# A change to a kernel

A Trainium2 kernel in raw Bass. Each change is traced through the code before it is run; then its result is given, and at the end why.

## The inputs

From the reference program:

~~~python
kernel_name = 'mk_flamingo_gated_d2_seqx_r8_daa9d4'
~~~

The reference program's inputs, by name, type and shape:

~~~text
x: float32 [16, 64, 256]
ctx_2048: float32 [16, 64, 256]
g_xattn: float32 [2]
g_ffn: float32 [2]
L0_xattn_ln_w: float32 [256]
L0_xattn_ln_b: float32 [256]
L0_xattn_wq: float32 [2048, 256]
L0_xattn_wq_scale: float32 []
L0_xattn_q_in_scale: float32 [256]
L0_xattn_wqx: float32 [2048, 256]
L0_xattn_wqx_scale: float32 []
L0_xattn_qx_in_scale: float32 [256]
L0_xattn_wk: float32 [1024, 256]
L0_xattn_wk_scale: float32 []
L0_xattn_k_in_scale: float32 [256]
L0_xattn_wv: float32 [1024, 256]
L0_xattn_wv_scale: float32 []
L0_xattn_v_in_scale: float32 [256]
L0_xattn_w_kv_x: float32 [2048, 256]
L0_xattn_qln_w: float32 [128]
L0_xattn_qln_b: float32 [128]
L0_xattn_kln_w: float32 [128]
L0_xattn_kln_b: float32 [128]
L0_xattn_qxln_w: float32 [128]
L0_xattn_qxln_b: float32 [128]
L0_xattn_kxln_w: float32 [128]
L0_xattn_kxln_b: float32 [128]
L0_xattn_wproj: float32 [256, 4096]
L0_xattn_proj_w_scale: float32 []
L0_xattn_proj_in_scale: float32 []
L0_xattn_proj_smooth: float32 [4096]
L0_ffn_router_w: float32 [32, 256]
L0_ffn_w_gate: float32 [32, 256, 96]
L0_ffn_w_up: float32 [32, 256, 96]
L0_ffn_w_down: float32 [32, 96, 256]
L1_xattn_gamma: float32 []
L1_ffn_gate_W_packed: int32 [2048, 128]
L1_ffn_gate_scales: float32 [2048, 8]
L1_ffn_up_W_packed: int32 [2048, 128]
L1_ffn_up_scales: float32 [2048, 8]
L1_ffn_down_W_packed: int32 [256, 1024]
L1_ffn_down_scales: float32 [256, 64]
~~~

## The kernel

This version passes the check below. Parts that the changes do not touch are left out, as marked.

~~~python
from contextlib import ExitStack
import numpy as np
import concourse.bass as bass
from concourse import mybir
ALU = mybir.AluOpType
ACT = mybir.ActivationFunctionType
AX = mybir.AxisListType
F32 = mybir.dt.float32
F32R = mybir.dt.float32r
BF16 = mybir.dt.bfloat16
U16 = mybir.dt.uint16
FP8 = mybir.dt.float8e4
I32 = mybir.dt.int32
P = 128
BATCH, SEQ, HID = 16, 64, 256
TOKENS = BATCH * SEQ
TILES = TOKENS // P
CH = HID // P
HEADS, GROUPS, HD = 16, 8, 128
HPG = HEADS // GROUPS
EPS = 1e-5
FP8_MAX = 448.0
V_LNW, V_LNB, V_IN, V_HLN, V_SMOOTH, V_SCALAR = 0, 2, 4, 12, 20, 52
S_WQ, S_WQX, S_WK, S_WV, S_PW, S_PI, S_GX0, S_GX1, S_GF0, S_GF1, S_GAMMA = range(V_SCALAR, V_SCALAR + 11)
N_VEC = V_SCALAR + 11
EXPERTS, EXPERT_ROWS = 32, 96
# ... lines 27 to 163 stand in the diff
        wt_hi = sb("wt_hi", [P, 2, CH, NB * P], F32R)
        wt_lo = sb("wt_lo", [P, 2, CH, NB * P], F32R)
        wp_hi = sb("wp_hi", [P, 2 * HPG, HID], F32R)
        wp_lo = sb("wp_lo", [P, 2 * HPG, HID], F32R)
        qT = sb("qT", [P, 2, BATCH, HPG, SEQ], F32)
        kT = sb("kT", [P, 2, TOKENS], F32)
        v_rows = sb("v_rows", [P, TILES, 2 * HD], F32)
        qn = sb("qn", [P, 2, 6, HD], F32)
        square = sb("square", [P, 6, HD], BF16)
        sumsq = sb("sumsq", [P, 2, 6], F32)
        rstd = sb("rstd6", [P, 2, 6], F32)
        mx = sb("mx", [P, 2, 8], F32)
# ... lines 176 to 186 stand in the diff
                 "out_ready", "out_added", "setup", "fin_step")
# ... lines 188 to 193 stand in the diff
            step(0, 0, 0, attend=False, output=False)
            step(0, 0, 1, output=False)
            with eng.Fori(1, GROUPS - 1, 2) as g:
                step(g, 1, 0)
# ... lines 198 to 203 left out
        def _(sp):
            def load_rows(g):
                if later(4 * g):
                    sp.wait_ge(s["wt_ready"], 4 * g)
                for j, name in enumerate(("wq", "wqx")):
                    src = a[name].rearrange("(g h d) i -> g d h i", h=HPG, d=HD)
                    sp.dma_start(w_rows[:, HPG * j:HPG * j + HPG, :], src[g]).then_inc(s["w_in"], 16)
                for j, (name, part) in enumerate((("wk", 0), ("w_kv_x", 0), ("w_kv_x", 1), ("wv", 0))):
                    src = a[name].rearrange("(r g d) i -> r g d i", g=GROUPS, d=HD)[part]
                    sp.dma_start(w_rows[:, 4 + j, :], src[g]).then_inc(s["w_in"], 16)
            def load_output_rows(g):
                if later(2 * g):
                    sp.wait_ge(s["wp_ready"], 2 * g)
# ... lines 217 to 222 stand in the diff
            with sp.Fori(1, GROUPS - 1) as g:
                load_output_rows(g)
                load_rows(g + 1)
            load_output_rows(GROUPS - 1)
        @block.tensor
        def _(pe):
            mm = nc.tensor.matmul
            def turn_weights(g, j, bank):
                if j == 0:
                    pe.wait_ge(s["w_in"], 96 * g + 96)
                c, half = divmod(j, 2)
                for b in range(4):
                    blk = 4 * half + b
                    last = mm(ps[:, bank, b * P:b * P + P], w_rows[:, blk, c * P:c * P + P],
                              centre[:] if blk < 6 else ident[:], start=True, stop=True)
                last.then_inc(s["wt_ready"], 1)
            def turn_output_weights(g, att, bank):
                if att == 0:
                    pe.wait_ge(s["wp_in"], 32 * g + 32)
# ... lines 242 to 245 left out
                last.then_inc(s["wp_ready"], 1)
# ... lines 247 to 302 left out
            def outputs(v, g):
                pe.wait_ge(s["catq_ready"], 2 * v + 2)
                pe.wait_ge(s["wp_lo_done"], 2 * g + 2)
# ... lines 306 to 314 left out
            def step(g, par, half, attend=True, output=True, more=True):
# ... lines 316 to 318 left out
                if half == 0:
                    pieces = [(lambda bank, j=j: turn_weights(g + 1, j, bank), "wt_lo_done", new + j + 1) for j in (0, 1, 2)]
                    pieces = pieces if more else [None, None, None]
                else:
# ... lines 323 to 328 stand in the diff
                if attend:
                    if half == 0:
                        pe.wait_ge(s["wp_lo_done"], 2 * g)
                    elif more:
                        pe.wait_ge(s["wt_lo_done"], new + 3)
# ... lines 334 to 336 left out
                if attend:
# ... lines 338 to 356 left out
                if attend:
# ... lines 358 to 360 left out
                if pieces[2]:
                    if attend:
                        pe.wait_ge(s["shifted"], 2 * u + 2)
                    pieces[2][0](S_BANK)
# ... lines 365 to 372 stand in the diff
            pe.wait_ge(s["wp_lo_done"], 2 * GROUPS)
            scores(u, 1, 0)
            scores(u, 1, 1)
            outputs(u - 1, GROUPS - 1)
# ... lines 377 to 384 left out
        def _(act):
            def weights_high(g, par, j, bank):
                c, half = divmod(j, 2)
                act.wait_ge(s["wt_ready"], 4 * g + j + 1)
                for col, n, scale in SCALED[half]:
                    dst = wt_hi[:, par, c, half * 512 + col:half * 512 + col + n]
                    src = ps[:, bank, col:col + n]
                    if scale is None:
                        last = nc.scalar.copy(dst, src)
                    else:
                        last = nc.scalar.activation(dst, src, ACT.Copy, scale=w_scale[:, scale + c:scale + c + 1])
                last.then_inc(s["wt_hi_done"], 1)
            def output_weights_high(g, j, bank):
                act.wait_ge(s["wp_ready"], 2 * g + j + 1)
                nc.scalar.copy(wp_hi[:, HPG * j:HPG * j + HPG, :].rearrange("p h o -> p (h o)"),
                               ps[:, bank, :]).then_inc(s["wp_hi_done"], 1)
            def squares(h, half, i):
# ... lines 402 to 407 left out
                for j in range(6):
                    bank = PROJ + 2 * (i % 2) + j // 4
                    last = nc.scalar.activation(square[:, j, :], ps[:, bank, (j % 4) * P:(j % 4) * P + P], ACT.Square,
                                                scale=float(HD) ** -0.5, accum_out=sumsq[:, i % 2, j:j + 1])
                last.then_inc(s["sq_done"], 1)
                nc.scalar.copy(v_rows[:, 4 * half + i, :], ps[:, PROJ + 2 * (i % 2) + 1, 256:512]).then_inc(s["v_copied"], 1)
            def keys(h, half, i):
                t = 4 * half + i
                act.wait_ge(s["tk_ready"], 4 * h + i + 1)
                for r in range(2):
                    last = nc.scalar.activation(kT[:, r, t * P:t * P + P], ps[:, PROJ + 2 * (i % 2) + 1, r * P:r * P + P],
                                                ACT.Identity, bias=vec[:, V_HLN + 5 + 2 * r:V_HLN + 6 + 2 * r],
                                                scale=vec[:, V_HLN + 4 + 2 * r:V_HLN + 5 + 2 * r])
                last.then_inc(s["tk_copied"], 1)
            def exponent(u, r):
                act.wait_ge(s["shifted"], 2 * u + r + 1)
                nc.scalar.activation(probs[:, r], probs[:, r], ACT.Exp, scale=float(HD) ** -0.5).then_inc(s["exp_done"], 1)
# ... lines 425 to 432 left out
            def step(g, par, half, attend=True, output=True, more=True):
# ... lines 434 to 450 left out
                if attend:
                    probs_out(u, 0)
                squares(h, half, 2)
                piece(1, PT_BANK)
                squares(h, half, 3)
                keys(h, half, 2)
                if attend:
# ... lines 458 to 465 stand in the diff
            exponent(u, 1)
            probs_out(u, 0)
# ... lines 468 to 473 stand in the diff
                pool.wait_ge(s["sq_done"], n + 1)
                if later(n - 1):
                    pool.wait_ge(s["normed"], n - 1)
                nc.gpsimd.tensor_tensor(rstd[:, i % 2, :], sumsq[:, i % 2, :], k.eps[:, 0:6], ALU.add
                                        ).then_inc(s["rstd_step"], 1)
                pool.wait_ge(s["rstd_step"], n + 1)
                nc.gpsimd.tensor_tensor(rstd[:, i % 2, :], rstd[:, i % 2, :], k.half_neg[:, 0:6], ALU.pow
                                        ).then_inc(s["rstd_ready"], 1)
            def normalise_probs(u, r):
                pool.wait_ge(s["rtotal_done"], 2 * u + r + 1)
                nc.gpsimd.tensor_tensor(probs[:, r], probs[:, r], total[:, r, :].unsqueeze(2).broadcast_to([P, 8, SEQ]),
                                        ALU.mult).then_inc(s["probs_ready"], 1)
            def step(g, par, half, attend=True, output=True, more=True):
                h = 2 * g + half
                rstd_of(h, 0)
                if attend:
                    normalise_probs(h - 1, 0)
                rstd_of(h, 1)
                if attend:
                    normalise_probs(h - 1, 1)
                rstd_of(h, 2)
                rstd_of(h, 3)
            all_steps(pool, step)
            u = 2 * GROUPS - 1
            normalise_probs(u, 0)
# ... lines 499 to 505 stand in the diff
                for col, n, scale in SCALED[half]:
                    cols = slice(half * 512 + col, half * 512 + col + n)
                    dst, high, src = wt_lo[:, par, c, cols], wt_hi[:, par, c, cols].bitcast(F32), ps[:, bank, col:col + n]
                    if scale is None:
                        last = nc.vector.tensor_tensor(dst, src, high, ALU.subtract)
                    else:
                        last = nc.vector.scalar_tensor_tensor(dst, src, w_scale[:, scale + c:scale + c + 1], high,
                                                              ALU.mult, ALU.subtract)
                last.then_inc(s["wt_lo_done"], 1)
            def output_weights_low(g, j, bank):
                dve.wait_ge(s["wp_hi_done"], 2 * g + j + 1)
                nc.vector.tensor_tensor(wp_lo[:, HPG * j:HPG * j + HPG, :].rearrange("p h o -> p (h o)"), ps[:, bank, :],
                                        wp_hi[:, HPG * j:HPG * j + HPG, :].rearrange("p h o -> p (h o)").bitcast(F32),
                                        ALU.subtract).then_inc(s["wp_lo_done"], 1)
            def normalise(h, i):
# ... lines 521 to 528 left out
                nc.vector.tensor_tensor(qn[:, i % 2, 4:6, :], ps[:, bank + 1, 0:256].rearrange("p (h d) -> p h d", h=2),
                                        rstd[:, i % 2, 4:6].unsqueeze(2).broadcast_to([P, 2, HD]), ALU.mult
                                        ).then_inc(s["normed"], 1)
# ... lines 532 to 540 left out
            def shift(u, r):
# ... lines 542 to 547 left out
                nc.vector.tensor_tensor(probs[:, r], scores, mx[:, r, :].unsqueeze(2).broadcast_to([P, 8, SEQ]),
                                        ALU.subtract).then_inc(s["shifted"], 1)
            def totals(u, r):
                dve.wait_ge(s["exp_done"], 2 * u + r + 1)
                nc.vector.tensor_reduce(total[:, r, :], probs[:, r], AX.X, ALU.add).then_inc(s["total_done"], 1)
                dve.wait_ge(s["total_done"], 2 * u + r + 1)
                nc.vector.reciprocal(total[:, r, :], total[:, r, :]).then_inc(s["rtotal_done"], 1)
# ... lines 555 to 565 left out
            def quantise(u, r):
# ... lines 567 to 570 left out
                def chain(ins):
                    steps[0] += 1
                    if steps[0] == 5:
                        ins.then_inc(s["catq_ready"], 1)
# ... lines 575 to 581 stand in the diff
                    rows = acc[:, 4 * half + 2 * j:4 * half + 2 * j + 2, :].rearrange("p t o -> p (t o)")
                    nc.vector.tensor_tensor(rows, rows, ps[:, CAT_BANK + j, :], ALU.add).then_inc(s["out_added"], 1)
            def step(g, par, half, attend=True, output=True, more=True):
                h = 2 * g + half
                u, ug = h - 1, (g if half else g - 1)
                def piece(n, bank):
                    if half == 0 or n == 0:
                        if more:
                            weights_low(g + 1, 1 - par, 3 * half + n, bank)
# ... lines 591 to 600 left out
                if attend:
                    shift(u, 1)
                normalise(h, 1)
                if attend:
                    totals(u, 1)
                piece(0, PT_BANK)
                if output:
                    add_outputs(u - 1, half)
                queries(h, half, 1)
# ... lines 610 to 626 stand in the diff
            totals(u, 0)
            quantise(u - 1, 1)
            shift(u, 1)
            totals(u, 1)
# ... lines 631 to 636 left out
            nc.vector.tensor_scalar(mx[:, 0, 0:1], vec[:, S_PW:S_PW + 1], vec[:, S_PI:S_PI + 1], k.gain[:, 0:1],
                                    ALU.mult, ALU.mult).then_inc(s["fin_step"], 1)
            dve.wait_ge(s["fin_step"], 2)
# ... lines 640 to 642 left out
def turn_normalised(nc, k, name, interleaved):
    x, ident, ps = k.x, k.ident, k.ps
    with ExitStack() as st:
        sb = lambda n, shape, dt: st.enter_context(nc.sbuf_tensor(name + n, shape, dt))
        sem = lambda n: st.enter_context(nc.semaphore(name + n))
        h = sb("h", [P, TILES, HID], F32)
        stats = sb("stats", [P, TILES, 6], F32)
        mv = sb("mv", [P, TILES, 2], F32)
        rstd = sb("rstd", [P, TILES], F32)
        stats_done, rstd_step, normed, turned, high = [sem(n) for n in ("stats_done", "rstd_step", "normed", "turned", "high")]
# ... lines 653 to 662 stand in the diff
                dve.wait_ge(high, j + 1)
                nc.vector.tensor_tensor(k.hT_lo[:, c, cols], ps[:, j, :], k.hT_hi[:, c, cols].bitcast(F32), ALU.subtract)
        @block.tensor
        def _(pe):
            pe.wait_ge(normed, TILES)
            for j in range(2 * CH):
                c, half = divmod(j, 2)
                for t in range(4):
                    rows = h[:, half * 4 + t, :]
                    src = rows.rearrange("p (j c) -> p c j", c=CH)[:, c, :] if interleaved else rows[:, c * P:c * P + P]
                    last = nc.tensor.transpose(ps[:, j, t * P:t * P + P], src, ident[:])
                last.then_inc(turned, 1)
        @block.scalar
        def _(act):
            for j in range(2 * CH):
                c, half = divmod(j, 2)
                act.wait_ge(turned, j + 1)
                nc.scalar.copy(k.hT_hi[:, c, half * 512:half * 512 + 512], ps[:, j, :]).then_inc(high, 1)
def route(nc, k, a):
    E, K = EXPERTS, 8
    ps, ident = k.ps, k.ident
    with ExitStack() as st:
        sb = lambda n, shape, dt: st.enter_context(nc.sbuf_tensor("route_" + n, shape, dt))
        sem = lambda n: st.enter_context(nc.semaphore("route_" + n))
# ... lines 687 to 695 left out
        r_in, split, logits_ready, shifted, exp_done, step, parts_ready, turned, copied = [
            sem(n) for n in ("r_in", "split", "logits_ready", "shifted", "exp_done", "step", "parts_ready", "turned", "copied")]
        block = st.enter_context(nc.Block())
# ... lines 699 to 701 left out
        def _(sp):
            sp.dma_start(r_rows[:], a["router"]).then_inc(r_in, 16)
        @block.tensor
        def _(pe):
            pe.wait_ge(split, 2)
            for n in range(TILES):
                steps = [(c, l, w) for c in range(CH) for l, w in ((k.hT_hi, r_hi), (k.hT_hi, r_lo), (k.hT_lo, r_hi))]
                for j, (c, left, w) in enumerate(steps):
                    last = nc.tensor.matmul(ps[:, 0, n * E:n * E + E], left[:, c, n * P:n * P + P], w[:, c, :],
                                            start=(j == 0), stop=(j == len(steps) - 1))
            last.then_inc(logits_ready, 1)
            pe.wait_ge(parts_ready, 2)
            for n in range(TILES):
                last = nc.tensor.transpose(ps[0:3 * E, 1, :].bitcast(BF16)[:, n * P:n * P + P],
                                           parts[:, n].rearrange("p c e -> p (c e)"), ident16[:])
            last.then_inc(turned, 1)
        @block.scalar
        def _(act):
            act.wait_ge(shifted, 1)
            nc.scalar.activation(probs[:], probs[:], ACT.Exp).then_inc(exp_done, 1)
            act.wait_ge(turned, 1)
            nc.scalar.copy(k.rwT[:], ps[0:3 * E, 1, :].bitcast(BF16)).then_inc(copied, 1)
        @block.vector
        def _(dve):
            n_step = [0]
            def chain(ins):
                n_step[0] += 1
                ins.then_inc(step, 1)
                dve.wait_ge(step, n_step[0])
# ... lines 731 to 742 left out
            for n in range(TILES):
                ins = nc.vector.max(top[:, n, :], probs[:, n, :])
# ... lines 745 to 760 left out
def gated_mlp(nc, k, a, name, moe, gain):
# ... lines 762 to 765 left out
    ps, x, ident = k.ps, k.x, k.ident
    func = ACT.Silu if moe else ACT.Gelu_apprx_tanh
    G_BANK, U_BANK, R_BANK, OUT = 0, 1, 2, 4
    with ExitStack() as st:
        sb = lambda n, shape, dt: st.enter_context(nc.sbuf_tensor(name + n, shape, dt))
        sem = lambda n: st.enter_context(nc.semaphore(name + n))
# ... lines 772 to 791 left out
        block = st.enter_context(nc.Block())
# ... lines 793 to 797 left out
        def _(sp):
            def load(j, b, free):
                if free:
                    if moe:
                        sp.wait_ge(s["d_done"], 2 * NBLK * (2 * j + b - 1))
                        sp.wait_ge(s["w_lo_done"], 2 * j + b - 1)
                    else:
                        sp.wait_ge(s["w_ready"], 2 * j + b - 1)
                if moe:
                    sp.dma_start(w_all[:, b, :], a["experts"][2 * j + b]).then_inc(s[f"w_in{b}"], 16)
                    sp.dma_start(pick[:, b, :], a["pick"][2 * j + b]).then_inc(s[f"w_in{b}"], 16)
                else:
                    sp.dma_start(codes[:, b], a["codes"][2 * j + b]).then_inc(s[f"w_in{b}"], 16)
                    sp.dma_start(w_scales[:, b], a["code_scales"][2 * j + b]).then_inc(s[f"w_in{b}"], 16)
            load(0, 0, False)
            load(0, 1, False)
            with sp.Fori(1, STEPS // 2) as j:
                load(j, 0, True)
                load(j, 1, True)
        @block.gpsimd
        def _(pool):
            nc.gpsimd.memset(zero[:], 0.0).then_inc(s["zeroed"], 1)
            def low(j, b, free):
                pool.wait_ge(s["w_hi_done"], 2 * j + b + 1)
                nc.gpsimd.tensor_tensor(w_lo[:, b, :], w_all[:, b, :], w_hi[:, b, :].bitcast(F32), ALU.subtract
                                        ).then_inc(s["w_lo_done"], 1)
            low(0, 0, False)
            low(0, 1, False)
            with pool.Fori(1, STEPS // 2) as j:
                low(j, 0, True)
                low(j, 1, True)
        @block.tensor
        def _(pe):
# ... lines 831 to 875 left out
            for o in range(CH):
                pe.wait_ge(s["out_copied"], 2 * o + 2)
                for t in range(TILES):
# ... lines 879 to 881 left out
                    if o == CH - 1 and t % 2:
                        last.then_inc(s["turned"], 1)
        @block.scalar
        def _(act):
            def high(j, b, free):
# ... lines 887 to 892 left out
                nc.scalar.copy(w_hi[:, b, :], w_all[:, b, :]).then_inc(s["w_hi_done"], 1)
            def unit(j, b, blk, half, first):
                v = 2 * NBLK * (2 * j + b) + 2 * blk + half
                act.wait_ge(s["g_ready"], v + 1)
                if not first:
                    act.wait_ge(s[used], v - 1)
                nc.scalar.activation(act_g[:, half, :], ps[:, G_BANK, :], func).then_inc(s["act_done"], 1)
            def inner_high(j, b, blk, half, first):
                v = 2 * NBLK * (2 * j + b) + 2 * blk + half
                act.wait_ge(s["inner_done"], v + 1)
                if not first:
                    act.wait_ge(s["d_done"], v - 1)
                nc.scalar.copy(in_hi[:, half, :], inner[:, half, :]).then_inc(s["in_hi_done"], 1)
            def steps(j, first):
                for b in range(2):
# ... lines 908 to 918 stand in the diff
                                high(j + 1, 0, True)
            high(0, 0, False)
            high(0, 1, False)
            steps(0, True)
# ... lines 923 to 927 left out
            for o in range(2 * CH):
                nc.scalar.copy(outT[:, o // 2, (o % 2) * 512:(o % 2) * 512 + 512], ps[:, OUT + o, :]).then_inc(s["out_copied"], 1)
        @block.vector
        def _(dve):
            def unpack(j, b, part, free):
                n = [0]
                def chain(ins):
                    n[0] += 1
                    ins.then_inc(s["unpack"], 1)
                    dve.wait_ge(s["unpack"], 4 * (2 * j + b) + n[0])
# ... lines 938 to 954 left out
            def unit(j, b, blk, half, first):
# ... lines 956 to 992 left out
        sb = lambda n, shape, dt: st.enter_context(nc.sbuf_tensor("moe_" + n, shape, dt))
# ... lines 994 to 1001 left out
        sb = lambda n, shape, dt: st.enter_context(nc.sbuf_tensor("ffn_" + n, shape, dt))
# ... lines 1003 to 1006 left out
C_HEADS, C_DIM, C_PARTS = 8, 8, 4
C_ROWS = C_DIM * C_PARTS
C_GROUP = P // C_ROWS
def channel_attention(nc, k, a):
    x, ident, vec, ps = k.x, k.ident, k.vec, k.ps
    with ExitStack() as st:
        sb = lambda n, shape, dt: st.enter_context(nc.sbuf_tensor("ca_" + n, shape, dt))
        sem = lambda n: st.enter_context(nc.semaphore("ca_" + n))
# ... lines 1015 to 1021 left out
        gain = sb("gain", [P, 1], F32)
        mx = sb("mx", [P, CH, P], F32)
        vmask = sb("vmask", [P, 2, CH, C_HEADS, P], F32)
        with ExitStack() as st1:
            sb1 = lambda n, shape, dt: st1.enter_context(nc.sbuf_tensor("ca_" + n, shape, dt))
            sem1 = lambda n: st1.enter_context(nc.semaphore("ca_" + n))
            c_rows = sb1("c_rows", [P, TILES, HID], F32)
# ... lines 1029 to 1031 left out
            stats = sb1("stats", [P, TILES, 6], F32)
            mv = sb1("mv", [P, TILES, 2], F32)
            rstd = sb1("rstd", [P, TILES], F32)
            s1 = {n: sem1(n) for n in ("c_in", "m_in", "stats_done", "rstd_step", "normed", "turned", "h_high", "c_high", "zeroed")}
            block = st1.enter_context(nc.Block())
            @block.sync
            def _(sp):
                sp.dma_start(c_rows[:], a["ctx"].rearrange("b s d -> (b s) d").rearrange("(n p) d -> p n d", p=P)).then_inc(s1["c_in"], 16)
                sp.dma_start(spread_in[:], a["spread"]).then_inc(s1["m_in"], 16)
                sp.dma_start(minus_in[:], a["minus"]).then_inc(s1["m_in"], 16)
            @block.gpsimd
            def _(pool):
                nc.gpsimd.memset(vmask[:], 0.0).then_inc(s1["zeroed"], 1)
                nc.gpsimd.memset(mx[:], 0.0)
                pool.wait_ge(s1["zeroed"], 1)
                for par in range(2):
# ... lines 1048 to 1054 stand in the diff
                for j in range(2 * CH):
                    c, half = divmod(j, 2)
                    for t in range(4):
                        last = nc.tensor.transpose(ps[:, j, t * P:t * P + P], c_rows[:, half * 4 + t, c * P:c * P + P], ident[:])
                    last.then_inc(s1["turned"], 1)
            @block.scalar
            def _(act):
                act.wait_ge(s1["c_in"], 16)
                nc.scalar.copy(c_hi[:], c_rows[:]).then_inc(s1["c_high"], 1)
                for j in range(2 * CH):
                    act.wait_ge(s1["turned"], j + 1)
                    nc.scalar.copy(cT[:, j // 2, (j % 2) * 512:(j % 2) * 512 + 512], ps[:, j, :])
                act.wait_ge(s1["m_in"], 32)
                nc.scalar.copy(spread[:], spread_in[:])
                nc.scalar.copy(minus[:], minus_in[:])
                act.wait_ge(s1["normed"], TILES)
# ... lines 1071 to 1077 stand in the diff
                dve.wait_ge(s1["h_high"], 1)
                nc.vector.tensor_tensor(h_lo[:], h[:], h_hi[:].bitcast(F32), ALU.subtract)
        qk_rows = sb("qk_rows", [P, 2, 2, 2, HID], F32R)
        mT = sb("mT", [P, HID], F32R)
# ... lines 1082 to 1084 left out
        s = {n: sem(n) for n in ("rep_ready", "rep_copied", "a_ready", "a_reduced", "mt_ready", "mt_copied", "b_ready",
# ... lines 1086 to 1088 left out
        block = st.enter_context(nc.Block())
# ... lines 1090 to 1094 left out
        def _(pe):
# ... lines 1096 to 1178 left out
        def _(act):
# ... lines 1180 to 1182 left out
            def batch(i, par, first=False, rows_after=True):
                for head in range(C_HEADS):
# ... lines 1185 to 1188 left out
                    nc.scalar.activation(probs[:, head % 4, :], ps[:, B_BANK + head % 2, :], ACT.Exp,
                                         scale=float(C_DIM) ** -0.5).then_inc(s["exp_done"], 1)
# ... lines 1191 to 1205 left out
        def _(pool):
            def values(i, par, first=False):
                if not first:
                    pool.wait_ge(s["pv_done"], C_HEADS * (2 * i + par - 1))
                flat = vmask[:, par].rearrange("p c h m -> p c (h m)")
                for head in range(C_HEADS):
                    col = head * P + par * 64 + head * C_DIM
                    src = cT[:].rearrange("p c (n b m) -> p c n b m", b=2, m=64)[:, :, i, par, head * C_DIM:head * C_DIM + C_DIM]
                    last = nc.gpsimd.tensor_copy(flat[:, :, col:col + C_DIM], src)
                last.then_inc(s["values_set"], 1)
            values(0, 0, first=True)
            values(0, 1, first=True)
            with pool.Fori(1, LAST + 1) as i:
                values(i, 0)
                values(i, 1)
        @block.vector
        def _(dve):
# ... lines 1223 to 1266 left out
def build(nc, a, out, stages):
    k = Core()
    with ExitStack() as ctx:
        sb = lambda name, shape, dt: ctx.enter_context(nc.sbuf_tensor(name, shape, dt))
        k.x = sb("x_rows", [P, TILES, HID], F32)
        k.ident = sb("ident", [P, P], F32)
        k.centre = sb("centre", [P, P], F32)
        k.vec = sb("vec", [P, N_VEC], F32)
        k.gain = sb("gain", [P, 4], F32)
        k.eps = sb("eps", [P, 8], F32)
        k.half_neg = sb("half_neg", [P, 8], F32)
        k.ps = ctx.enter_context(nc.psum_tensor("ps", [P, 8, 512], F32))
# ... lines 1279 to 1281 left out
        with nc.Block() as block:
            @block.sync
            def _(sp):
                sp.dma_start(out.rearrange("b s d -> (b s) d").rearrange("(n p) d -> p n d", p=P), k.x[:]).then_inc(stored, 16)
                sp.wait_ge(stored, 16)
# ... lines 1287 to 1345 left out
~~~

## The check

Each version is built for the chip and then run in the instruction-level simulator with its race detector on. The run must end, and the outputs must be finite and agree with the reference within bounds. A version can fail by a data race, a semaphore race, a deadlock, NaN or inf, wrong values, a read of memory that it has not written, or a refusal by the build. The simulator fills memory that was never written with NaN and refuses most reads of bytes that still belong to an earlier tile.

## Change 1, to the kernel above

~~~diff
--- before.py
+++ after.py
@@ -27,137 +27,53 @@
 STEPS = 8
 class Core:
     pass
-def row_norm_vector(nc, dve, x, h, stats, mv, stats_out, rstd, rstd_in, done, s0, d0, ready=None):
+def row_stats(nc, dve, x, stats, mv, stats_out, s0, ready=None):
+    for f in range(2):
+        for n in range(4 * f, 4 * f + 4):
+            if ready is not None:
+                dve.wait_ge(*ready(n))
+            nc.vector.bn_stats(stats[:, n, :], x[:, n, :]).then_inc(stats_out, 1)
+        for n in range(4 * f, 4 * f + 4):
+            dve.wait_ge(stats_out, s0 + 4 * f + n + 1)
+            nc.vector.bn_aggr(mv[:, n, :], stats[:, n, :]).then_inc(stats_out, 1)
+def row_rstd(nc, pool, mv, rstd, half_neg, stats_in, s0, chain, c0):
+    for f in range(2):
+        cols = slice(4 * f, 4 * f + 4)
+        pool.wait_ge(stats_in, s0 + 8 * f + 8)
+        nc.gpsimd.tensor_scalar(rstd[:, cols], mv[:, cols, 1], 1.0, EPS, ALU.mult, ALU.add).then_inc(chain, 1)
+        pool.wait_ge(chain, c0 + 2 * f + 1)
+        nc.gpsimd.tensor_tensor(rstd[:, cols], rstd[:, cols], half_neg[:, cols], ALU.pow).then_inc(chain, 1)
+def row_scale(nc, dve, x, h, mv, rstd, rstd_in, d0, done):
     for n in range(TILES):
-        if ready is not None:
-            dve.wait_ge(ready[0], ready[1])
-        nc.vector.bn_stats(stats[:, n, :], x[:, n, :]).then_inc(stats_out, 1)
-    for n in range(TILES):
-        dve.wait_ge(stats_out, s0 + n + 1)
-        nc.vector.bn_aggr(mv[:, n, :], stats[:, n, :]).then_inc(stats_out, 1)
-    dve.wait_ge(rstd_in, d0)
-    for n in range(TILES):
+        if n % 4 == 0:
+            dve.wait_ge(rstd_in, d0 + 2 * (n // 4) + 2)
         nc.vector.tensor_scalar(h[:, n, :], x[:, n, :], mv[:, n, 0:1], rstd[:, n:n + 1],
                                 ALU.subtract, ALU.mult).then_inc(done, 1)
-def row_norm_gpsimd(nc, pool, mv, rstd, half_neg, stats_in, s0, chain, c0):
-    pool.wait_ge(stats_in, s0)
-    nc.gpsimd.tensor_scalar(rstd[:, :], mv[:, :, 1], 1.0, EPS, ALU.mult, ALU.add).then_inc(chain, 1)
-    pool.wait_ge(chain, c0 + 1)
-    nc.gpsimd.tensor_tensor(rstd[:, :], rstd[:, :], half_neg[:, 0:TILES], ALU.pow).then_inc(chain, 1)
-def gated_attention(nc, k, a):
-    with ExitStack() as ctx:
-        gated_attention_in(nc, k, a, ctx)
-def gated_attention_in(nc, k, a, ctx):
-    sb = lambda name, shape, dt: ctx.enter_context(nc.sbuf_tensor(name, shape, dt))
-    sem = lambda name: ctx.enter_context(nc.semaphore(name))
-    x, ident, vec, ps = k.x, k.ident, k.vec, k.ps
-    xq = sb("xq", [P, 4, CH, TOKENS], F32R)
-    ctx_hi = sb("ctx_hi", [P, CH, TOKENS], F32R)
-    ctx_lo = sb("ctx_lo", [P, CH, TOKENS], F32R)
-    w_scale = sb("w_scale", [P, 3 * CH + CH], F32)
-    r_smooth = sb("r_smooth", [P, 2, HEADS], F32)
-    half_neg = k.half_neg
-    with ExitStack() as st:
-        sb1 = lambda name, shape, dt: st.enter_context(nc.sbuf_tensor(name, shape, dt))
-        sem1 = lambda name: st.enter_context(nc.semaphore(name))
-        c_rows = sb1("c_rows", [P, TILES, HID], F32)
-        h = sb1("h", [P, TILES, HID], F32)
-        stats = sb1("stats", [P, TILES, 6], F32)
-        mv = sb1("mv", [P, TILES, 2], F32)
-        rstd = sb1("rstd", [P, TILES], F32)
-        r_in = sb1("r_in", [P, 8], F32)
-        lnT = sb1("lnT", [P, 512], F32)
-        y16 = sb1("y16", [P, 4, 512], BF16)
-        e16 = sb1("e16", [P, 4, 512], BF16)
-        x_in, c_in, v_in, i_in, cst_in = [sem1(f"in_{i}") for i in "xcvik"]
-        stats_done, rstd_done, normed, prep = sem1("stats_done"), sem1("rstd_done"), sem1("normed"), sem1("prep")
-        turned, taken, q_step, c_turned, c_taken = [sem1(i) for i in ("turned", "taken", "q_step", "c_turned", "c_taken")]
-        block = st.enter_context(nc.Block())
-        @block.sync
-        def _(sp):
-            sp.dma_start(x[:], a["x"].rearrange("b s d -> (b s) d").rearrange("(n p) d -> p n d", p=P)).then_inc(x_in, 16)
-            sp.dma_start(ident[:], a["ident"]).then_inc(i_in, 16)
-            sp.dma_start(c_rows[:], a["ctx"].rearrange("b s d -> (b s) d").rearrange("(n p) d -> p n d", p=P)).then_inc(c_in, 16)
-            sp.wait_ge(c_in, 16)
-        @block.scalar
-        def _(act):
-            act.dma_start(vec[:], a["vec"]).then_inc(v_in, 16)
-            act.dma_start(k.centre[:], a["centre"]).then_inc(cst_in, 16)
-            act.wait_ge(cst_in, 16)
-            act.wait_ge(v_in, 16)
-            nc.scalar.activation(k.gain[:, :], vec[:, S_GX0:S_GF1 + 1], ACT.Tanh)
-            for j in range(2 * CH):
-                act.wait_ge(c_turned, j + 1)
-                c, half = divmod(j, 2)
-                nc.scalar.copy(ctx_hi[:, c, half * 512:half * 512 + 512], ps[:, 4 + j, :]).then_inc(c_taken, 1)
-        @block.gpsimd
-        def _(pool):
-            nc.gpsimd.memset(k.eps[:], EPS)
-            nc.gpsimd.memset(half_neg[:], -0.5).then_inc(rstd_done, 1)
-            pool.wait_ge(rstd_done, 1)
-            row_norm_gpsimd(nc, pool, mv, rstd, half_neg, stats_done, 2 * TILES, rstd_done, 1)
-            row_norm_gpsimd(nc, pool, mv, rstd, half_neg, stats_done, 4 * TILES, rstd_done, 3)
-        @block.tensor
-        def _(pe):
-            pe.wait_ge(i_in, 16)
-            pe.wait_ge(c_in, 16)
-            for j in range(2 * CH):
-                c, half = divmod(j, 2)
-                for t in range(4):
-                    last = nc.tensor.transpose(ps[:, 4 + j, t * P:t * P + P],
-                                               c_rows[:, half * 4 + t, c * P:c * P + P], ident[:])
-                last.then_inc(c_turned, 1)
-            pe.wait_ge(normed, 2 * TILES)
-            for j in range(2 * CH):
-                c, half = divmod(j, 2)
-                for t in range(4):
-                    last = nc.tensor.transpose(ps[:, j, t * P:t * P + P],
-                                               h[:, half * 4 + t, c * P:c * P + P], ident[:])
-                last.then_inc(turned, 1)
-        @block.vector
-        def _(dve):
-            n_step = [0]
-            def chain(ins):
-                n_step[0] += 1
-                ins.then_inc(q_step, 1)
-                dve.wait_ge(q_step, n_step[0])
-            dve.wait_ge(x_in, 16)
-            row_norm_vector(nc, dve, x, h, stats, mv, stats_done, rstd, rstd_done, normed, 0, 3)
-            row_norm_vector(nc, dve, h, h, stats, mv, stats_done, rstd, rstd_done, normed,
-                            2 * TILES, 5, ready=(normed, TILES))
-            dve.wait_ge(v_in, 16)
-            nc.vector.reciprocal(r_in[:], vec[:, V_IN:V_IN + 8])
-            nc.vector.reciprocal(r_smooth[:], vec[:, V_SMOOTH:V_SMOOTH + 2 * HEADS].rearrange("p (a h) -> p a h", a=2))
-            for t in range(4):
-                chain(nc.vector.tensor_scalar(w_scale[:, CH * t:CH * t + CH], vec[:, V_IN + CH * t:V_IN + CH * t + CH],
-                                              vec[:, S_WQ + t:S_WQ + t + 1], None, ALU.mult))
-            for j in range(2 * CH):
-                c, half = divmod(j, 2)
-                cols = slice(half * 512, half * 512 + 512)
-                dve.wait_ge(c_taken, j + 1)
-                nc.vector.tensor_tensor(ctx_lo[:, c, cols], ps[:, 4 + j, :], ctx_hi[:, c, cols].bitcast(F32), ALU.subtract)
-            for j in range(2 * CH):
-                c, half = divmod(j, 2)
-                cols = slice(half * 512, half * 512 + 512)
-                dve.wait_ge(turned, j + 1)
-                chain(nc.vector.tensor_scalar(lnT[:], ps[:, j, :], vec[:, V_LNW + c:V_LNW + c + 1],
-                                              vec[:, V_LNB + c:V_LNB + c + 1], ALU.mult, ALU.add))
-                scales = r_in[:].rearrange("p (t c) -> p c t", c=CH)[:, c, :]
-                chain(nc.vector.tensor_tensor(y16[:], lnT[:].unsqueeze(1).broadcast_to([P, 4, 512]),
-                                              scales.unsqueeze(2).broadcast_to([P, 4, 512]), ALU.mult))
-                round_to_fp8(nc, chain, y16[:], e16[:], xq[:, :, c, cols])
-    gated_attention_groups(nc, k, a, xq, ctx_hi, ctx_lo, w_scale, r_smooth)
 def round_to_fp8(nc, chain, y, e, out):
     chain(nc.vector.tensor_scalar(y, y, -FP8_MAX, FP8_MAX, ALU.max, ALU.min))
     chain(nc.vector.tensor_scalar(e.bitcast(U16), y.bitcast(U16), 0x7F80, None, ALU.bitwise_and))
     chain(nc.vector.tensor_scalar(e, e, 2.0 ** -6, 24.0, ALU.max, ALU.mult))
     chain(nc.vector.tensor_tensor(y, y, e, ALU.add))
     chain(nc.vector.tensor_tensor(out, y, e, ALU.subtract))
-def gated_attention_groups(nc, k, a, xq, ctx_hi, ctx_lo, w_scale, r_smooth):
+def gated_attention(nc, k, a):
     x, ident, centre, vec, ps = k.x, k.ident, k.centre, k.vec, k.ps
     with ExitStack() as st:
         sb = lambda name, shape, dt: st.enter_context(nc.sbuf_tensor(name, shape, dt))
         sem = lambda name: st.enter_context(nc.semaphore(name))
+        c_rows = sb("c_rows", [P, TILES, HID], F32)
+        h_rows = sb("h_rows", [P, TILES, HID], F32)
+        stats = sb("stats", [P, TILES, 6], F32)
+        mv = sb("mv", [P, TILES, 2], F32)
+        row_std = sb("row_std", [P, TILES], F32)
+        r_in = sb("r_in", [P, 8], F32)
+        lnT = sb("lnT", [P, 512], F32)
+        scaled16 = sb("scaled16", [P, 2, 4, 512], BF16)
+        power16 = sb("power16", [P, 4, 512], BF16)
+        xq = sb("xq", [P, 4, CH, TOKENS], F32R)
+        ctx_hi = sb("ctx_hi", [P, CH, TOKENS], F32R)
+        ctx_lo = sb("ctx_lo", [P, CH, TOKENS], F32R)
+        w_scale = sb("w_scale", [P, 4 * CH], F32)
+        r_smooth = sb("r_smooth", [P, 2, HEADS], F32)
         NB = 8
         w_rows = sb("w_rows", [P, NB, HID], F32)
         wp_rows = sb("wp_rows", [P, CH, 2, HPG * HD], F32)
@@ -176,11 +92,12 @@
         total = sb("total", [P, 2, 8], F32)
         probs = sb("probs", [P, 2, 8, SEQ], F32)
         pT = sb("pT", [P, 4, 2, P], F32)
-        y16 = sb("y16b", [P, HPG, 512], BF16)
-        e16 = sb("e16b", [P, HPG, 512], BF16)
+        y16, e16 = scaled16[:, 0, 0:HPG], power16[:, 0:HPG]
         catq = sb("catq", [P, 2, HPG, 512], F32R)
         acc = sb("acc", [P, TILES, HID], F32)
-        names = ("w_in", "wp_in", "wt_ready", "wt_hi_done", "wt_lo_done", "wp_ready", "wp_hi_done", "wp_lo_done",
+        names = ("x_in0", "x_in1", "c_in", "v_in", "ident_in", "centre_in", "stats_done", "row_std_done", "row_normed", "c_turned", "c_high",
+                 "c_low", "params_ready", "rows_turned", "affine_done", "scaled", "x_round", "quantised",
+                 "w_in", "wp_in", "wt_ready", "wt_hi_done", "wt_lo_done", "wp_ready", "wp_hi_done", "wp_lo_done",
                  "proj_ready", "sq_done", "rstd_step", "rstd_ready", "normed", "v_copied", "tq_ready", "tk_ready",
                  "tq_copied", "tk_copied", "scores_ready", "max_done", "shifted", "exp_done", "total_done",
                  "rtotal_done", "probs_ready", "pt_ready", "pt_copied", "pv_ready", "cat_taken", "round_step", "catq_ready",
@@ -188,6 +105,7 @@
         s = {n: sem("g_" + n) for n in names}
         block = st.enter_context(nc.Block())
         PROJ, S_BANK, PT_BANK, CAT_BANK = 0, 4, 5, 6
+        ROW_BANKS = (0, 1, 6, 7)
         def later(n):
             return not isinstance(n, int) or n > 0
         def all_steps(eng, step):
@@ -217,6 +135,11 @@
                 for att in range(2):
                     src = a["wproj"].rearrange("(c o) (t g f) -> t g o c f", o=P, t=2, g=GROUPS)[att]
                     sp.dma_start(wp_rows[:, :, att, :], src[g]).then_inc(s["wp_in"], 16)
+            x_rows = a["x"].rearrange("b s d -> (b s) d").rearrange("(n p) d -> p n d", p=P)
+            for f in range(2):
+                sp.dma_start(x[:, 4 * f:4 * f + 4, :], x_rows[:, 4 * f:4 * f + 4, :]).then_inc(s[f"x_in{f}"], 16)
+            sp.dma_start(ident[:], a["ident"]).then_inc(s["ident_in"], 16)
+            sp.dma_start(c_rows[:], a["ctx"].rearrange("b s d -> (b s) d").rearrange("(n p) d -> p n d", p=P)).then_inc(s["c_in"], 16)
             load_rows(0)
             load_output_rows(0)
             load_rows(1)
@@ -323,6 +246,8 @@
                     first = (lambda bank: turn_weights(g + 1, 3, bank), "wt_lo_done", new + 4) if more else None
                     pieces = [first] + [(lambda bank, j=j: turn_output_weights(g, j, bank), "wp_lo_done", 2 * g + j + 1)
                                         for j in (0, 1)]
+                if not attend or not output:
+                    pe.wait_ge(s["quantised"], CH * half + CH)
                 if half == 0:
                     pe.wait_ge(s["wt_lo_done"], new)
                 project(h, half, 0, par)
@@ -365,8 +290,28 @@
                 if attend:
                     values(u, uh, 1)
                 turn_tile(h, 3)
+            pe.wait_ge(s["ident_in"], 16)
+            pe.wait_ge(s["c_in"], 16)
+            for j in range(2 * CH):
+                half, c = divmod(j, CH)
+                for t in range(4):
+                    last = nc.tensor.transpose(ps[:, j, t * P:t * P + P], c_rows[:, half * 4 + t, c * P:c * P + P], ident[:])
+                last.then_inc(s["c_turned"], 1)
+            pe.wait_ge(s["centre_in"], 16)
             for j in range(4):
-                turn_weights(0, j, PROJ + j)
+                turn_weights(0, j, 4 + j)
+            for j in range(2 * CH):
+                half, c = divmod(j, CH)
+                pe.wait_ge(s["row_normed"], TILES + 4 * half + 4)
+                if half == 0:
+                    pe.wait_ge(s["c_low"], j + 1)
+                else:
+                    pe.wait_ge(s["wt_lo_done"], j + 1)
+                for t in range(4):
+                    last = nc.tensor.transpose(ps[:, ROW_BANKS[j], t * P:t * P + P],
+                                               h_rows[:, half * 4 + t, c * P:c * P + P], ident[:])
+                last.then_inc(s["rows_turned"], 1)
+            pe.wait_ge(s["c_low"], 2 * CH)
             pe.wait_ge(s["setup"], 1)
             all_steps(pe, step)
             u = 2 * GROUPS - 1
@@ -458,8 +403,30 @@
                     probs_out(u, 1)
                 piece(2, S_BANK)
                 keys(h, half, 3)
+            act.dma_start(vec[:], a["vec"]).then_inc(s["v_in"], 16)
+            act.dma_start(centre[:], a["centre"]).then_inc(s["centre_in"], 16)
+            act.wait_ge(s["v_in"], 16)
+            nc.scalar.activation(k.gain[:, :], vec[:, S_GX0:S_GF1 + 1], ACT.Tanh)
+            for j in range(2 * CH):
+                half, c = divmod(j, CH)
+                act.wait_ge(s["c_turned"], j + 1)
+                nc.scalar.copy(ctx_hi[:, c, half * 512:half * 512 + 512], ps[:, j, :]).then_inc(s["c_high"], 1)
+            act.wait_ge(s["params_ready"], 6)
             for j in range(4):
-                weights_high(0, 0, j, PROJ + j)
+                weights_high(0, 0, j, 4 + j)
+            for j in range(2 * CH):
+                half, c = divmod(j, CH)
+                act.wait_ge(s["rows_turned"], j + 1)
+                if j > 0:
+                    act.wait_ge(s["scaled"], 4 * j)
+                nc.scalar.activation(lnT[:], ps[:, ROW_BANKS[j], :], ACT.Identity, bias=vec[:, V_LNB + c:V_LNB + c + 1],
+                                     scale=vec[:, V_LNW + c:V_LNW + c + 1]).then_inc(s["affine_done"], 1)
+                act.wait_ge(s["affine_done"], j + 1)
+                if j >= 2:
+                    act.wait_ge(s["quantised"], j - 1)
+                for t in range(4):
+                    nc.scalar.activation(scaled16[:, j % 2, t, :], lnT[:], ACT.Copy, scale=r_in[:, CH * t + c:CH * t + c + 1]
+                                         ).then_inc(s["scaled"], 1)
             all_steps(act, step)
             u = 2 * GROUPS - 1
             exponent(u, 0)
@@ -468,6 +435,11 @@
             probs_out(u, 1)
         @block.gpsimd
         def _(pool):
+            nc.gpsimd.memset(k.eps[:], EPS)
+            nc.gpsimd.memset(k.half_neg[:], -0.5).then_inc(s["row_std_done"], 1)
+            pool.wait_ge(s["row_std_done"], 1)
+            row_rstd(nc, pool, mv, row_std, k.half_neg, s["stats_done"], 0, s["row_std_done"], 1)
+            row_rstd(nc, pool, mv, row_std, k.half_neg, s["stats_done"], 2 * TILES, s["row_std_done"], 5)
             nc.gpsimd.memset(pT[:], 0.0).then_inc(s["setup"], 1)
             def rstd_of(h, i):
                 n = 4 * h + i
@@ -499,7 +471,20 @@
             normalise_probs(u, 1)
         @block.vector
         def _(dve):
-            nc.vector.memset(acc[:], 0.0).then_inc(s["fin_step"], 1)
+            def quantise_rows(j):
+                half, c = divmod(j, CH)
+                n = [0]
+                def chain(ins):
+                    n[0] += 1
+                    if n[0] == 5:
+                        ins.then_inc(s["quantised"], 1)
+                    else:
+                        ins.then_inc(s["x_round"], 1)
+                        dve.wait_ge(s["x_round"], 4 * j + n[0])
+                dve.wait_ge(s["scaled"], 4 * j + 4)
+                if j > 0:
+                    dve.wait_ge(s["quantised"], j)
+                round_to_fp8(nc, chain, scaled16[:, j % 2], power16[:], xq[:, :, c, half * 512:half * 512 + 512])
             def weights_low(g, par, j, bank):
                 c, half = divmod(j, 2)
                 dve.wait_ge(s["wt_hi_done"], 4 * g + j + 1)
@@ -575,7 +560,7 @@
                     else:
                         ins.then_inc(s["round_step"], 1)
                         dve.wait_ge(s["round_step"], 4 * (2 * u + r) + steps[0])
-                round_to_fp8(nc, chain, y16[:], e16[:], catq[:, r])
+                round_to_fp8(nc, chain, y16, e16, catq[:, r])
             def add_outputs(v, half):
                 for j in range(2):
                     dve.wait_ge(s["out_ready"], 2 * v + j + 1)
@@ -610,17 +595,42 @@
                 if attend:
                     take(u, ug, 0)
                 piece(1, PT_BANK)
+                if not attend:
+                    quantise_rows(2)
                 normalise(h, 2)
                 if attend:
                     quantise(u, 0)
+                else:
+                    quantise_rows(3)
                 queries(h, half, 2)
                 normalise(h, 3)
                 piece(2, S_BANK)
                 if attend:
                     take(u, ug, 1)
                 queries(h, half, 3)
+            row_stats(nc, dve, x, stats, mv, s["stats_done"], 0, ready=lambda n: (s[f"x_in{n // 4}"], 16))
+            dve.wait_ge(s["v_in"], 16)
+            nc.vector.reciprocal(r_in[:], vec[:, V_IN:V_IN + 8]).then_inc(s["params_ready"], 1)
+            nc.vector.reciprocal(r_smooth[:], vec[:, V_SMOOTH:V_SMOOTH + 2 * HEADS].rearrange("p (a h) -> p a h", a=2)
+                                 ).then_inc(s["params_ready"], 1)
+            for t in range(4):
+                nc.vector.tensor_scalar(w_scale[:, CH * t:CH * t + CH], vec[:, V_IN + CH * t:V_IN + CH * t + CH],
+                                        vec[:, S_WQ + t:S_WQ + t + 1], None, ALU.mult).then_inc(s["params_ready"], 1)
+            row_scale(nc, dve, x, h_rows, mv, row_std, s["row_std_done"], 1, s["row_normed"])
+            row_stats(nc, dve, h_rows, stats, mv, s["stats_done"], 2 * TILES, ready=lambda n: (s["row_normed"], n + 1))
+            nc.vector.memset(acc[:], 0.0).then_inc(s["fin_step"], 1)
+            for j in range(2 * CH):
+                half, c = divmod(j, CH)
+                cols = slice(half * 512, half * 512 + 512)
+                dve.wait_ge(s["c_high"], j + 1)
+                nc.vector.tensor_tensor(ctx_lo[:, c, cols], ps[:, j, :], ctx_hi[:, c, cols].bitcast(F32), ALU.subtract
+                                        ).then_inc(s["c_low"], 1)
+            row_scale(nc, dve, h_rows, h_rows, mv, row_std, s["row_std_done"], 5, s["row_normed"])
+            dve.wait_ge(s["params_ready"], 6)
             for j in range(4):
-                weights_low(0, 0, j, PROJ + j)
+                weights_low(0, 0, j, 4 + j)
+            quantise_rows(0)
+            quantise_rows(1)
             all_steps(dve, step)
             u = 2 * GROUPS - 1
             shift(u, 0)
@@ -653,10 +663,11 @@
         block = st.enter_context(nc.Block())
         @block.gpsimd
         def _(pool):
-            row_norm_gpsimd(nc, pool, mv, rstd, k.half_neg, stats_done, 2 * TILES, rstd_step, 0)
+            row_rstd(nc, pool, mv, rstd, k.half_neg, stats_done, 0, rstd_step, 0)
         @block.vector
         def _(dve):
-            row_norm_vector(nc, dve, x, h, stats, mv, stats_done, rstd, rstd_step, normed, 0, 2)
+            row_stats(nc, dve, x, stats, mv, stats_done, 0)
+            row_scale(nc, dve, x, h, mv, rstd, rstd_step, 0, normed)
             for j in range(2 * CH):
                 c, half = divmod(j, 2)
                 cols = slice(half * 512, half * 512 + 512)
@@ -908,11 +919,11 @@
                     for blk in range(NBLK):
                         for half in range(2):
                             n = (b * NBLK + blk) * 2 + half
-                            unit(j, b, blk, half, first and n < 2)
                             if n > 0:
                                 inner_high(j, (n - 1) // (2 * NBLK), (n - 1) // 2 % NBLK, (n - 1) % 2, first and n < 3)
                             elif not first:
                                 inner_high(j - 1, 1, NBLK - 1, 1, False)
+                            unit(j, b, blk, half, first and n < 2)
                             if n == 1 and not first:
                                 high(j, 1, True)
                             if n == 2 * NBLK + 1 and not (isinstance(j, int) and j == STEPS // 2 - 1):
@@ -1048,7 +1059,7 @@
                     for head in range(C_HEADS):
                         col = (1 - par) * 64 + head * C_DIM
                         nc.gpsimd.memset(vmask[:, par, :, head, col:col + C_DIM], 1.0)
-                row_norm_gpsimd(nc, pool, mv, rstd, k.half_neg, s1["stats_done"], 2 * TILES, s1["rstd_step"], 0)
+                row_rstd(nc, pool, mv, rstd, k.half_neg, s1["stats_done"], 0, s1["rstd_step"], 0)
             @block.tensor
             def _(pe):
                 pe.wait_ge(s1["c_in"], 16)
@@ -1071,7 +1082,8 @@
                 nc.scalar.copy(h_hi[:], h[:]).then_inc(s1["h_high"], 1)
             @block.vector
             def _(dve):
-                row_norm_vector(nc, dve, x, h, stats, mv, s1["stats_done"], rstd, s1["rstd_step"], s1["normed"], 0, 2)
+                row_stats(nc, dve, x, stats, mv, s1["stats_done"], 0)
+                row_scale(nc, dve, x, h, mv, rstd, s1["rstd_step"], 0, s1["normed"])
                 nc.vector.tensor_scalar(gain[:], vec[:, S_GAMMA:S_GAMMA + 1], k.gain[:, 1:2], None, ALU.mult)
                 dve.wait_ge(s1["c_high"], 1)
                 nc.vector.tensor_tensor(c_lo[:], c_rows[:], c_hi[:].bitcast(F32), ALU.subtract)
~~~

### Trace

1. Hunks in order.
 - Row norm is split into `row_stats`, `row_rstd`, `row_scale`, each in halves of four tiles.
 - The setup block merges into `gated_attention`: its buffers are allocated beside the group buffers, and `y16`/`e16` become views of `scaled16`/`power16`.
 - 18 semaphores are added, and `ROW_BANKS = (0, 1, 6, 7)`.
 - SP loads x in halves, then ident and ctx.
 - PE: ctx turns into banks 0-3, weights into 4-7, rows into `ROW_BANKS`, and `quantised` waits in two steps.
 - ACT: `vec` and `centre` DMAs, tanh, ctx high, weights high, affine and scale.
 - Pool: eps and half_neg memsets, two `row_rstd`.
 - DVE: the remaining setup, and `quantise_rows` 2 and 3 inside the first step.
 - `turn_normalised` and `channel_attention` call the new helpers.
 - `gated_mlp` puts `inner_high` before `unit` on ACT.

2. `row_stats` counts, s0=0. f=0: four `bn_stats` give 1-4, and aggr n waits n+1 (1..4), ending at 8. f=1: `bn_stats` 4-7 give 9-12, and aggr n=4 waits 0+4+4+1=9, n=7 waits 12, ending at 16. `row_rstd` waits 8 and 16. Each wait names the right producer, all on one in-order DVE queue.

3. `row_rstd` chain. The half_neg memset gives 1. With c0=1: 2, wait 2, 3; then 4, wait 4, 5. `row_scale` with d0=1 waits 3 at n=0 and 5 at n=4. Second pass, c0=5 and d0=5: 7 and 9. At the other two call sites, c0=0 and d0=0: waits 2 and 4 against increments to 2 and 4. These agree.

4. Can the second pass overwrite `row_std` or `mv` too early? Pool's second write waits stats 16+8=24, posted by an aggr queued after all eight first `row_scale`. The Trainium skill on PSUM calls the VectorE queue strict FIFO, so the readers are ahead of it. DVE's second aggr into `mv` comes after `row_scale` waited for 5, hence after Pool's first reads. `h_rows[n]` is read by `bn_stats` after `row_normed >= n+1`. The in-place scale finishes at 16; PE waits 12 for half 0 and 16 for half 1. No overlap remains.

5. Space, bytes per partition.
 - xq 32768, ctx 16384, c_rows and h_rows 16384: 65536.
 - stats, mv, row_std, r_in 320; lnT 2048; scaled16 8192; power16 4096; w_scale and r_smooth 160: 80352.
 - w_rows 8192, wp_rows 4096, wt 32768, wp 8192: 133600.
 - qT 16384, kT 8192, v_rows 8192, qn 6144, square 1536: 174048.
 - sumsq, rstd, mx, total 224; probs 4096; pT 4096; catq 8192; acc 8192: 198848.
 - Core: x 8192, ident and centre 1024, vec 252, gain, eps, half_neg 80: 208396.
 The SBUF page gives about 208 KiB usable. That leaves about 4,400 bytes. Lines 1279 to 1281 are left out; nothing printed shows another large tensor there, so it fits, tightly.

6. Startup banks. ctx turns fill 0-3. ACT copies bank j, then `c_high`; DVE subtracts after `c_high >= j+1`, then `c_low`. Weights fill 4-7 with `4 + j` on all three engines. Row j=0 into bank 0 waits `c_low >= 1`; j=1 into bank 1 waits 2; j=2 into bank 6 waits `wt_lo_done >= 3`, the low pass of weight j=2 in bank 6; j=3 into bank 7 waits 4. Each bank is drained by both readers first.

7. Does step 0 hit a bank that ACT still reads? Projection uses 0-3. `quantised >= 2` follows `scaled` 8, which follows the affine reads of banks 0 and 1. Banks 2 and 3 are closed by `pe.wait_ge(s["c_low"], 2 * CH)`. Banks 4 and 5 were read before `wt_lo_done` 4, which PE awaited at row j=3. Banks 6 and 7 are still read by ACT rows 2 and 3; `CAT_BANK` work comes only with attend, and step(0,0,1) has attend=True, output=False, so it waits `quantised >= 4`. `turn_tile`'s bank is in left-out lines; `keys` reads its result from PROJ banks.

8. ACT/DVE ring on `scaled16`. ACT j=0: affine, self-wait 1, four scales to 4. j=1: waits `scaled` 4 before rewriting lnT. j=2 writes slot 0 after `quantised >= 1`; j=3 writes slot 1 after 2. DVE j waits `scaled` 4j+4 and `quantised` j; `x_round` is 4j+1..4j+4, and the fifth op posts `quantised`. All counts agree.

9. Deadlock in this ring? DVE issues rows 0 and 1 before its steps, so ACT finishes j=3 without PE's step 0. DVE rows 2 and 3 sit between `piece(1)` and `queries(h, half, 2)` of step 0, needing `scaled` 12 and 16, both posted before ACT's steps. PE enters step 1 at `quantised` 4, and DVE's step 0 needs only PE's step 0. Earlier, ctx low needs only ACT's copies; weights_high needs `params_ready` 1+1+4=6, posted before DVE's first wait on ACT's copies. SP's `load_rows(1)` waits `wt_ready` 4, posted at startup. No cycle.

10. `y16 = scaled16[:, 0, 0:HPG]` against `quantise_rows(2)`: its last op posts `quantised` 3, which DVE awaits in `quantise_rows(3)`, ahead of the step's `take` and `quantise`, and ACT's last slot 0 write precedes `scaled` 12, which DVE awaited. The shared power16 is DVE only, and row 3's last read of it posts `quantised` 4, which PE awaits in step(0,0,1) before the scores that DVE waits for there. Closed.

11. Removed block boundary: who orders `k.gain`, `k.eps` and `vec`? Tanh writes `k.gain` without an increment, but ACT's later copies post `c_high`, which DVE awaits before its final read; ACT is FIFO. The eps memset precedes the half_neg memset, whose increment Pool awaits, and each Q7 core reads its own partitions. `vec` is awaited through `v_in` by ACT and DVE; `centre` and `ident` are awaited by PE. `r_smooth` and `w_scale` are covered by `params_ready` 6 on both.

12. Values and operands. Affine then scale to bf16 matches the old product form: `r_in[:, CH*t+c]` is the same element as the old rearranged view. Identity with pointer bias and scale, and Copy with pointer scale, are ScalarE forms reading PSUM or SBUF. (half, c) ordering is used on every side, with columns `half * 512`. Pool touches no PSUM.

13. `gated_mlp`: ACT at n now runs inner_high(n-1) and then unit(n). inner_high(n-1) waits `inner_done` n and `d_done` n-2, which come from unit n-1 and down unit n-3, not from unit n. Hand run: n=0 unit 0; n=1 inner_high 0, unit 1; n=2 inner_high 1, unit 2. At a later j, n=0 takes the previous last unit first, still backward. Could another engine have relied on `in_hi_done` implying unit n's read of `G_BANK`? PE's lines 831 to 875 are left out; an explicit `act_done` semaphore exists, so nothing printed shows that reliance.

14. Weighing: no count, bank or buffer disagrees. The riskiest new access is PE writing CAT banks 6 and 7 after ACT's row reads, closed by `pe.wait_ge(s["quantised"], CH * half + CH)` at 4. Residual risks are the about 4.3 KiB of space and the unseen MLP lines. The forecast is that it passes.

Verdict before the run: it passes the check (chance of passing: 84 in 100).

### Result

The version passed the check.

## Why change 1 passed

A near version failed with a semaphore race:

~~~text
SemaphoreRace: DVE (I-3141) waits for semaphore $100 g_x_in >= 16, which can be met by SP (I-52) (incremented it to 16) and also by SP (I-53) (incremented it to 32): on hardware the wait may pass after either.
~~~

From that version to this one:

~~~diff
--- before.py
+++ after.py
@@ -32,5 +32,5 @@
         for n in range(4 * f, 4 * f + 4):
             if ready is not None:
-                dve.wait_ge(ready[0], ready[1](n))
+                dve.wait_ge(*ready(n))
             nc.vector.bn_stats(stats[:, n, :], x[:, n, :]).then_inc(stats_out, 1)
         for n in range(4 * f, 4 * f + 4):
@@ -96,5 +96,5 @@
         catq = sb("catq", [P, 2, HPG, 512], F32R)
         acc = sb("acc", [P, TILES, HID], F32)
-        names = ("x_in", "c_in", "v_in", "ident_in", "centre_in", "stats_done", "row_std_done", "row_normed", "c_turned", "c_high",
+        names = ("x_in0", "x_in1", "c_in", "v_in", "ident_in", "centre_in", "stats_done", "row_std_done", "row_normed", "c_turned", "c_high",
                  "c_low", "params_ready", "rows_turned", "affine_done", "scaled", "x_round", "quantised",
                  "w_in", "wp_in", "wt_ready", "wt_hi_done", "wt_lo_done", "wp_ready", "wp_hi_done", "wp_lo_done",
@@ -138,5 +138,5 @@
             x_rows = a["x"].rearrange("b s d -> (b s) d").rearrange("(n p) d -> p n d", p=P)
             for f in range(2):
-                sp.dma_start(x[:, 4 * f:4 * f + 4, :], x_rows[:, 4 * f:4 * f + 4, :]).then_inc(s["x_in"], 16)
+                sp.dma_start(x[:, 4 * f:4 * f + 4, :], x_rows[:, 4 * f:4 * f + 4, :]).then_inc(s[f"x_in{f}"], 16)
             sp.dma_start(ident[:], a["ident"]).then_inc(s["ident_in"], 16)
             sp.dma_start(c_rows[:], a["ctx"].rearrange("b s d -> (b s) d").rearrange("(n p) d -> p n d", p=P)).then_inc(s["c_in"], 16)
@@ -609,5 +609,5 @@
                     take(u, ug, 1)
                 queries(h, half, 3)
-            row_stats(nc, dve, x, stats, mv, s["stats_done"], 0, ready=(s["x_in"], lambda n: 16 * (n // 4) + 16))
+            row_stats(nc, dve, x, stats, mv, s["stats_done"], 0, ready=lambda n: (s[f"x_in{n // 4}"], 16))
             dve.wait_ge(s["v_in"], 16)
             nc.vector.reciprocal(r_in[:], vec[:, V_IN:V_IN + 8]).then_inc(s["params_ready"], 1)
@@ -618,5 +618,5 @@
                                         vec[:, S_WQ + t:S_WQ + t + 1], None, ALU.mult).then_inc(s["params_ready"], 1)
             row_scale(nc, dve, x, h_rows, mv, row_std, s["row_std_done"], 1, s["row_normed"])
-            row_stats(nc, dve, h_rows, stats, mv, s["stats_done"], 2 * TILES, ready=(s["row_normed"], lambda n: n + 1))
+            row_stats(nc, dve, h_rows, stats, mv, s["stats_done"], 2 * TILES, ready=lambda n: (s["row_normed"], n + 1))
             nc.vector.memset(acc[:], 0.0).then_inc(s["fin_step"], 1)
             for j in range(2 * CH):
~~~

The easiest place to break is the split load of x. SP issues two `dma_start` calls with no wait between them, and DVE starts `bn_stats` on the first four tiles before the second half is needed. The near version sent both increments to `g_x_in` and waited for 16 there. Its message names the pair: SP (I-52), incrementing to 16, and SP (I-53), incrementing to 32, either of which can meet DVE (I-3141)'s wait.

In this version `.then_inc(s[f"x_in{f}"], 16)` gives each half its own semaphore, and `ready=lambda n: (s[f"x_in{n // 4}"], 16)` makes tiles 0 to 3 wait on `x_in0` and tiles 4 to 7 on `x_in1`. `dve.wait_ge(*ready(n))` carries that choice. Sixteen on either one then means exactly one DMA.

The deciding rule comes from the message: a wait must not be meetable by an increment that it does not count and that is ordered neither after the wait nor after the increments it counts. The Trainium skill's DMA page gives the chip's reason. Up to 16 engines finish independently, so with two DMAs in flight on one semaphore the later one's completions can fill the earlier one's count. A stale read of x in the near version was not run on a chip.

The other shared counters do not have this fault: `w_in` is awaited at `96 * g + 96`, the full sum of its six DMAs, and `load_rows(1)` waits `wt_ready` 4 first.

The trace in hindsight. The outcome was right, but the risk that the near run exposes was never tested. Step 1 notes "SP loads x in halves", and step 11 closes `vec`, `centre` and `ident`; no step pairs `x_in0` and `x_in1` with their waits. Steps 2 to 4, 6 and 8 carry the forecast, and their counts hold on recounting, as do the sum of 208396 bytes in step 5 and the 18 semaphores in step 1. Parts of steps 7, 9, 10 and 13 rest on left-out lines (the `turn_tile` bank, `take`, PE's MLP loop). The pass settles for this check the unseen MLP lines and the space doubt that step 14 left open; it settles nothing about the chip.

To carry over. When one load is split into several DMAs so that a consumer can start on the first part, check that each partial wait has a semaphore fed by that DMA alone, or that the wait asks for the full sum of all DMAs in flight on it, or that each DMA it does not count is issued only after the wait has passed or after the DMAs it counts have completed.
